# A change to a kernel

A Trainium2 kernel in raw Bass. Each change is traced through the code before it is run; then its result is given, and at the end why.

## The inputs

The reference program's inputs, by name, type and shape:

~~~text
L0_attn_a_x: float32 [4, 1024, 128]
L0_attn_a_Wk: float32 [128, 128]
L0_attn_a_Wq: float32 [128, 128]
L0_attn_a_Wv: float32 [128, 128]
L0_attn_a_Wo: float32 [128, 128]
L0_attn_a_bo: float32 [128]
L0_attn_a_kln_w: float32 [8]
L0_attn_a_kln_b: float32 [8]
L0_attn_a_qln_w: float32 [8]
L0_attn_a_qln_b: float32 [8]
L0_attn_b_ternary_factor_u: float32 [1024, 128]
L0_attn_b_ternary_factor_v: float32 [1024, 128]
L0_ffn_ln1_g: float32 [128]
L0_ffn_ln1_b: float32 [128]
L0_ffn_attn_w: float32 [128, 128]
L0_ffn_ln2_g: float32 [128]
L0_ffn_ln2_b: float32 [128]
L0_ffn_gate_w: float32 [8, 128]
L0_ffn_gate_proj: float32 [8, 512, 128]
L0_ffn_up_proj: float32 [8, 512, 128]
L0_ffn_down_proj: float32 [8, 128, 512]
~~~

## The kernel

This version passes the check below. Parts that the changes do not touch are left out, as marked.

~~~python
from contextlib import ExitStack
import concourse.bass as bass
from concourse import mybir
F32 = mybir.dt.float32
F32R = mybir.dt.float32r
BF16 = mybir.dt.bfloat16
U32 = mybir.dt.uint32
I32 = mybir.dt.int32
ALU = mybir.AluOpType
ACT = mybir.ActivationFunctionType
AX = mybir.AxisListType
P = 128
BATCH, SEQ, DIM = 4, 1024, 128
TILES = SEQ // P
ALL = BATCH * TILES
HALF = 512
# ... lines 17 to 24 left out
EXPERTS, INTER = 8, 512
# ... lines 26 to 28 left out
TOP = 2
UNROLL = 8
HALVES = 2
FULL_NB = TOP * ALL // HALVES - (EXPERTS - 1)
HALF_NB = TOP * ALL // HALVES + EXPERTS - 1
NB = TOP * ALL + EXPERTS - 1
RING = 4
ROW = DIM + 2
DUMP = TOP * ALL * P
CLEARED = range(0, NB, RING)
def scattered_by(blocks, i):
    return 16 * len(range(i, blocks, RING))
# ... lines 41 to 49 left out
def row_moments(dve, link, stats, mean, spread, work, tiles, spread_twice=None):
    even, odd = stats[:, 0:tiles, 1], stats[:, 0:tiles, 4]
    link(dve.tensor_tensor(mean, even, odd, ALU.add))
    link(dve.tensor_tensor(work, even, odd, ALU.subtract))
    link(dve.scalar_tensor_tensor(out=work, in0=work, scalar=0.25, in1=work, op0=ALU.mult, op1=ALU.mult))
    link(dve.tensor_tensor(spread, stats[:, 0:tiles, 2], stats[:, 0:tiles, 5], ALU.add))
    link(dve.scalar_tensor_tensor(out=spread, in0=spread, scalar=1.0 / DIM, in1=work, op0=ALU.mult, op1=ALU.add))
    link(dve.tensor_scalar(mean, mean, 0.5, None, ALU.mult))
    if spread_twice is not None:
        link(dve.tensor_scalar(spread_twice, spread, 1.0 + EPS, EPS * EPS, ALU.mult, ALU.add))
    return dve.tensor_scalar(spread, spread, EPS, None, ALU.add)
MOMENT_LINKS = 6
def half_columns(a):
    n = ALL // HALVES
    return slice(a * n, (a + 1) * n), slice(2 * a * n, (2 * a + 1) * n), slice((2 * a + 1) * n, (2 * a + 2) * n)
def half_moments(dve, link, k, a):
    mine, plain, twice = half_columns(a)
    return row_moments(dve, link, k["stats"][:, mine, :], k["x_mean"][:, mine], k["x_dev"][:, plain], k["x_work"][:, :],
                       ALL // HALVES, k["x_dev"][:, twice])
def half_deviations(act, k, a):
    _, plain, twice = half_columns(a)
    both = k["x_dev"][:, plain.start:twice.stop]
    return act.activation(both, both, ACT.Sqrt)
def half_scales(dve, link, k, a):
    mine, plain, twice = half_columns(a)
    both = slice(plain.start, twice.stop)
    link(dve.reciprocal(k["x_rstd"][:, both], k["x_dev"][:, both]))
    return dve.scalar_tensor_tensor(out=k["x_away"][:, mine], in0=k["x_mean"][:, mine], scalar=-1.0, in1=k["x_rstd"][:, twice],
                                    op0=ALU.mult, op1=ALU.mult)
# ... lines 79 to 86 stand in the diff
            while numbers:
                n = 1
                while n < len(numbers) and numbers[n] == numbers[0] + n:
                    n += 1
                pool.sem_clear(range(numbers[0], numbers[0] + n))
                del numbers[:n]
def setup_phase(nc, d, k):
    with ExitStack() as ctx, ExitStack() as phase:
        def sb(name, shape, dt=F32):
            return ctx.enter_context(nc.sbuf_tensor(name, shape, dt))
        sems = []
        def sem(name):
            sems.append(ctx.enter_context(nc.semaphore(name)))
            return sems[-1]
        small_raw = sb("small_raw", [P, 2, DIM])
        row_twice = sb("row_twice", [P, 1])
        vec_row = sb("vec_row", [1, 4 * HD + DIM])
        ones_row = sb("ones_row", [1, P])
        vec_rows = ctx.enter_context(nc.psum_tensor("vec_rows", [P, HALF], F32))
        small_turned = ctx.enter_context(nc.psum_tensor("small_turned", [P, HALF], F32))
        row_numbers = ctx.enter_context(nc.psum_tensor("row_numbers", [P, HALF], F32))
# ... lines 108 to 115 left out
        block = phase.enter_context(nc.Block())
        @block.sync
        def _(sp):
            sp.dma_start(k["x"][:, 0:TILES * DIM].rearrange("p (n e) -> p n e", e=DIM),
                         d["x"][0].rearrange("(n p) e -> p n e", p=P)).then_inc(x_in, 16)
            for i, name in enumerate(("qln_w", "qln_b", "kln_w", "kln_b")):
# ... lines 122 to 124 left out
            for i, name in enumerate(("Wq", "Wk", "Wv")):
# ... lines 126 to 129 left out
            for i, name in enumerate(("ln1_g", "ln1_b", "ln2_g", "ln2_b")):
# ... lines 131 to 134 left out
        @block.scalar
# ... lines 136 to 139 left out
        @block.gpsimd
# ... lines 141 to 158 left out
        @block.vector
# ... lines 160 to 185 left out
        @block.tensor
# ... lines 187 to 199 left out
        phase.close()
        clear_semaphores(nc, sems)
def attention_phase(nc, d, k):
# ... lines 203 to 210 left out
    with ExitStack() as ctx, ExitStack() as phase:
        def sb(name, shape, dt=F32):
            return ctx.enter_context(nc.sbuf_tensor(name, shape, dt))
        sems = []
        def sem(name):
            sems.append(ctx.enter_context(nc.semaphore(name)))
            return sems[-1]
        stats, mean, spread, work, dev, rstd = (sb(n, [P, TILES, 6] if n == "a_stats" else [P, TILES]) for n in
# ... lines 219 to 239 left out
        banks = [ctx.enter_context(nc.psum_tensor(f"a_bank{i}", [P, HALF], F32)) for i in range(RINGS)]
        o_acc = ctx.enter_context(nc.psum_tensor("a_o_acc", [P, SEQ], F32))
        x_in, rows_clear, link_sem, var_ready, dev_ready, z_ready, stack_ready, shift_ready = (
# ... lines 243 to 249 left out
        block = phase.enter_context(nc.Block())
# ... lines 251 to 264 left out
        def max_units():
            for qt in range(TILES):
                w = (qt + 1) * P
                for part, (k0, k1) in enumerate(((0, min(w, HALF)), (HALF, w)) if w > HALF else ((0, w),)):
# ... lines 269 to 273 left out
        LAST_OF = [max(i for i, s in enumerate(SCORES) if s[0] == j) for j in range(TILES)]
        DIAGONAL = {max(i for i, s in enumerate(SCORES) if s[0] == j and s[3] == j * P): j for j in range(TILES)}
        FIRST_HIGH = min(i for i, s in enumerate(SCORES) if s[3] == HALF)
# ... lines 277 to 284 left out
        def sequence(g, prev, prep, follows):
            first_stack = 4 if g == GROUPS - 1 else 0
            begin, end, made = PLACE[first_stack + 4], 36, 0
            for i in range(SCORE_UNITS):
# ... lines 289 to 291 left out
                for step in [s for s, at in enumerate(PLACE) if at == i]:
# ... lines 293 to 313 left out
                for step in [s for s, at in enumerate(PLACE) if at == i]:
# ... lines 315 to 320 left out
                    if prep and g == 1:
                        if step < 3:
                            yield ("token_stats", "token_dev", "token_norm")[step], 0
# ... lines 324 to 369 left out
        @block.sync
        def _(sp):
            for nb in range(1, BATCH):
                sp.dma_start(k["x"][:, nb * TILES * DIM:(nb + 1) * TILES * DIM].rearrange("p (n e) -> p n e", e=DIM),
                             d["x"][nb].rearrange("(n p) e -> p n e", p=P)).then_inc(x_in, 16)
            def clear_sent(name):
                for n in CLEARED:
                    m = min(RING, NB - n)
# ... lines 378 to 393 left out
            clear_sent("f1")
# ... lines 395 to 397 left out
            for b in range(BATCH - 1):
# ... lines 399 to 401 left out
            u = Units(BATCH - 1, UNITS_BEFORE)
# ... lines 403 to 405 left out
        @block.tensor
        def _(pe):
            def turn_tiles(u, src, tiles, *made):
                out = u.next()
                u.wait_empty(pe, *made)
                for i, t in enumerate(tiles):
# ... lines 412 to 418 left out
            def turn_z(u, nb, tiles):
                pe.wait_ge(z_ready, nb + 1)
                return turn_tiles(u, lambda t: z[:, t, :], tiles)
# ... lines 422 to 473 left out
            def project_out(u, n, turned):
                out = u.next()
                u.wait_empty(pe, turned)
                for i, t in enumerate(tiles_of(n)):
# ... lines 478 to 512 left out
            z_made = {tiles[0]: turn_z(u, 0, tiles) for tiles in OPENING_TILES}
# ... lines 514 to 524 left out
            for b in range(BATCH - 1):
# ... lines 526 to 532 left out
            b, u = BATCH - 1, Units(BATCH - 1, UNITS_BEFORE)
# ... lines 534 to 538 left out
            normed = [turn_out(u, GROUPS * BATCH - 1, n) for n in range(HALVES_OF)]
# ... lines 540 to 542 left out
        @block.scalar
        def _(act):
            def token_dev(nb):
                act.wait_ge(var_ready, 2 * nb + 1)
                act.activation(dev[:, :], spread[:, :], ACT.Sqrt).then_inc(dev_ready, 1)
            def first_head_dev():
                act.wait_ge(first_var, 1)
                act.activation(qk_dev[:, :, :, 0:GROUP], qk_var[:, :, :, 0:GROUP], ACT.Sqrt).then_inc(first_dev, 1)
            def head_dev(nb, heads=slice(0, HEADS)):
                act.wait_ge(var_ready, 2 * nb + 2)
                act.activation(qk_dev[:, :, :, heads], qk_var[:, :, :, heads], ACT.Sqrt).then_inc(dev_ready, 1)
            def empty_z(u, tiles):
                src = u.next()
                u.wait_full(act)
                act.copy(zT[:, tiles[0] * P:(tiles[-1] + 1) * P], src[:, 0:len(tiles) * P]).then_inc(u.free(), 1)
# ... lines 558 to 605 left out
            for tiles in OPENING_TILES:
                empty_z(u, tiles)
# ... lines 608 to 617 left out
            for b in range(BATCH - 1):
# ... lines 619 to 623 left out
            b, u = BATCH - 1, Units(BATCH - 1, UNITS_BEFORE)
            for g in (1, 2, 3):
                group(u, b, g, True, False, g < GROUPS - 1)
            empty_out(GROUPS * BATCH - 1)
# ... lines 628 to 632 left out
        @block.gpsimd
        def _(pool):
# ... lines 635 to 698 left out
            for b in range(BATCH - 1):
# ... lines 700 to 704 left out
            b, u = BATCH - 1, Units(BATCH - 1, UNITS_BEFORE)
            for g in (1, 2, 3):
                group(u, b, g, True, False, g < GROUPS - 1)
        @block.vector
        def _(dve):
            flat_stats = k["stats"][:, :, :].rearrange("p t s -> p (t s)")
            def x_tile(nb, t):
                return k["x"][:, ds((nb * TILES + t) * DIM, DIM)]
            def token_stats(link, nb):
                if not (isinstance(nb, int) and nb == 0):
                    dve.wait_ge(x_in, 16 * (BATCH - 1))
                for t in range(TILES):
                    ins = dve.bn_stats(stats[:, t, :], x_tile(nb, t))
                link(ins)
                row_moments(dve, link, stats, mean[:, :], spread[:, :], work[:, :], TILES).then_inc(var_ready, 1)
            def token_norm(link, nb):
                dve.wait_ge(dev_ready, 2 * nb + 1)
                link(dve.reciprocal(rstd[:, :], dev[:, :]))
                for t in range(TILES):
                    ins = dve.tensor_scalar(z[:, t, :], x_tile(nb, t), mean[:, t:t + 1], rstd[:, t:t + 1], ALU.subtract, ALU.mult)
                ins.then_inc(z_ready, 1)
            def square_sums(link, nb, heads=slice(0, HEADS)):
# ... lines 727 to 731 left out
                dve.tensor_scalar(var, var, 1.0 / HD, EPS, ALU.mult, ALU.add).then_inc(var_ready, 1)
            def head_rstd(nb, heads=slice(0, HEADS)):
                dve.wait_ge(dev_ready, 2 * nb + 2)
                dve.reciprocal(qk_rstd[:, :, :, heads], qk_dev[:, :, :, heads]).then_inc(rstd_ready, 1)
            def first_group(u, link):
# ... lines 737 to 750 left out
                link(dve.reciprocal(qk_rstd[:, :, :, heads], qk_dev[:, :, :, heads]))
# ... lines 752 to 787 left out
            def normalise(u, link, g, n):
# ... lines 789 to 792 left out
                link(dve.reciprocal(o_den[:, mine, :], o[:, :, :, HD]))
# ... lines 794 to 807 left out
            def out_stats(b, n):
                for t in range(2 * n, 2 * n + 2):
                    ins = dve.bn_stats(flat_stats[:, ds((b * TILES + t) * 6, 6)], x_tile(b, t))
                if b == BATCH // HALVES - 1 and n == TILES // 2 - 1:
# ... lines 812 to 816 left out
            def group(u, link, b, g, prev, prep, follows):
                ahead, projected = (g + 1) % GROUPS, []
                for what, n in sequence(g, prev, prep, follows):
# ... lines 820 to 837 left out
                    elif what == "token_stats":
                        token_stats(link, b + 1)
# ... lines 840 to 846 left out
            token_stats(link, 0)
# ... lines 848 to 864 left out
            for b in range(BATCH - 1):
# ... lines 866 to 870 left out
            b = BATCH - 1
# ... lines 872 to 882 left out
        phase.close()
        clear_semaphores(nc, sems)
def moe_phase(nc, d, k, name, first_time, out_dram=None):
    GROUPS_ALL = ALL // GTOK
    HALF_GROUPS = GROUPS_ALL // HALVES
# ... lines 888 to 892 left out
    HALF_TILES = ALL // HALVES
    FLAT = HALF_TILES * EXPERTS
    SENT = TOP * HALF_TILES
# ... lines 896 to 899 left out
    with ExitStack() as ctx, ExitStack() as phase:
        def sb(n, shape, dt=F32):
            return ctx.enter_context(nc.sbuf_tensor(f"{name}_{n}", shape, dt))
        sems = []
        def sem(n):
            sems.append(ctx.enter_context(nc.semaphore(f"{name}_{n}")))
            return sems[-1]
        def pair(n):
            return [ctx.enter_context(nc.psum_tensor(f"{name}_{n}{i}", [P, HALF], F32)) for i in range(2)]
        LAST = ALL - TILES
        mean2, work2, spread2, dev2, rstd2 = (sb(n, [P, HALF_TILES]) for n in ("mean2", "work2", "spread2", "dev2", "rstd2"))
        h = sb("h", [P, ALL * DIM])
        y_away = sb("y_away", [P, HALF_TILES])
        norm_all = sb("norm_all", [P, ALL, ROW])
        logits, pick, other, chosen = (sb(n, [P, ALL, EXPERTS]) for n in ("logits", "pick", "other", "chosen"))
        count0, count1, place = (sb(n, [P, HALF_TILES, EXPERTS]) for n in ("count0", "count1", "place"))
# ... lines 916 to 921 left out
        beyond, places_of = sb("beyond", [P, HALF_TILES, EXPERTS]), sb("places_of", [P, TOP, HALF_TILES, EXPERTS])
        at_block = sb("at_block", [P, NB, ZONES * EXPERTS])
        expert_sum, zone, code_of = sb("expert_sum", [P, NB]), sb("zone", [P, NB]), sb("code_of", [P, NB])
        expert_of = sb("expert_of", [1, NB], I32)
# ... lines 926 to 939 left out
        y_rows = [sb(f"y_rows{i}", [P, DIM]) for i in range(RING)]
        sent_rows, back_rows = k["sent_rows", name], k["back_rows"]
        landing = [h[:, :], norm_all[:, :, :].rearrange("p t e -> p (t e)")]
        norm, normT = inner, silu
        gate, up, out = pair("gate"), pair("up"), pair("out")
        inner_turn = out
        t_turn, y_ps = (ctx.enter_context(nc.psum_tensor(f"{name}_{n}", [P, HALF], F32)) for n in ("t_turn", "y_ps"))
        tally = [t_turn, y_ps]
        raw_in = [sem(f"raw_in{i}") for i in range(RAWS)]
        weight_full, weight_hi, weight_free, down_taken = (
            sem(n) for n in ("weight_full", "weight_hi", "weight_free", "down_taken"))
        link_sem, stats_done, var_ready, dev_ready, scale_ready = (
            sem(n) for n in ("link", "stats_done", "var_ready", "dev_ready", "scale_ready"))
        last_stats, y_part, late_y_done = (sem(n) for n in ("last_stats", "y_part", "late_y_done"))
        y_done, norm_ready, turn_full, normT_ready, product_full, product_free = (
            sem(n) for n in ("y_done", "norm_ready", "turn_full", "normT_ready", "product_full", "product_free"))
        norm_kept, gap_ready, ratio_ready = (sem(n) for n in ("norm_kept", "gap_ready", "ratio_ready"))
# ... lines 957 to 964 stand in the diff
            sem(n) for n in ("t_turned", "t32_ready", "goes_ready", "t_hi_ready", "t_lo_ready", "gate_full", "up_full",
                             "inner_turned", "y_full", "y_ready"))
        silu_ready, inner_ready, innerT_ready = (
            [sem(f"{n}{i}") for i in range(2)] for n in ("silu_ready", "inner_ready", "innerT_ready"))
        landed = [sem(f"landed{g}") for g in range(GROUPS_ALL)]
        first_added, token_done = sem("first_added"), sem("token_done")
        out_stored = sem("out_stored")
        weights_kept, weights_in = sem("weights_kept"), sem("weights_in")
        prepared = [*w_hi, *w_lo, w_down]
        PIECES = 2
        PIECE = UNITS * P // PIECES
        KEPT = UNITS * P // HALF
        factors_in, factors_scaled, factors_turned, factors_kept = (
# ... lines 978 to 984 stand in the diff
            e, mat = divmod(c - DOWNS, 2)
            return e, mat, slice(e * INTER, (e + 1) * INTER)
        def beside(a, turn_no, g):
            if not (a and first_time):
                return range(0)
            at = DOWNS + 2 * (turn_no * HALF_GROUPS + g)
            return range(at, at + 2)
        def groups(a):
            return range(a * HALF_GROUPS, (a + 1) * HALF_GROUPS)
        def step_of(a, turn_no, g):
            return (2 * a + turn_no) * HALF_GROUPS + g - a * HALF_GROUPS
        def tiles(a):
            return slice(a * HALF_TILES, (a + 1) * HALF_TILES)
        @block.sync
        def _(sp):
            if not first_time:
                for i, w in enumerate(prepared):
# ... lines 1002 to 1004 left out
            for c in range(CHUNKS if first_time else 0):
# ... lines 1006 to 1020 left out
            def kept_by(n):
                return KEPT * len(prepared) * (n - UNROLL) // (NB - UNROLL)
            def bring_back(a):
                sp.wait_ge(x_summed, SUM_PARTS)
                for i, s in enumerate(scattered):
                    sp.wait_ge(s, scattered_by((HALF_NB, NB)[a], i))
                rows = back_rows[0:DUMP, :].rearrange("(t p n) e -> p t n e", p=P, n=TOP)
                for g in range(HALF_GROUPS):
                    at = a * HALF_TILES + g * GTOK
                    sp.dma_start(landing[a][:, g * TOP * COLS:(g + 1) * TOP * COLS].rearrange("p (t n e) -> p t n e", n=TOP, e=DIM),
                                 rows[:, at:at + GTOK, :, :]).then_inc(landed[a * HALF_GROUPS + g], 16)
            if first_time:
                sp.wait_ge(weight_full, CHUNKS)
                for rows, src in ((slice(0, RANK), "u"), (slice(RANK, P), "v")):
                    sp.dma_start(factors[rows], d[src].rearrange("(c r) z -> r c z", r=RANK)).then_inc(factors_in, 16)
            sp.wait_ge(sent[0], 16 * SENT)
            for n in range(UNROLL):
                load(n)
            if first_time:
                sp.wait_ge(weight_free, CHUNKS - DOWNS)
                sp.wait_ge(down_taken, DOWNS)
            for n in range(UNROLL, NB):
                if n == FULL_NB:
                    sp.wait_ge(sent[1], 16 * SENT)
                sp.wait_ge(goes_ready, n - UNROLL + 1)
                load(n)
                if first_time:
                    for piece in range(kept_by(n), kept_by(n + 1)):
                        keep_weights(piece)
                if n == BACK_AFTER:
# ... lines 1051 to 1056 stand in the diff
                sp.wait_ge(token_done, GTOK * (g + 1))
                sp.dma_start(rows[:, g * GTOK:(g + 1) * GTOK, :], x[:, g * GTOK:(g + 1) * GTOK, :]).then_inc(out_stored, 16)
            if out_dram is not None:
                for g in groups(0):
                    store(g)
            if out_dram is not None:
                bring_back(1)
                for g in groups(1):
                    store(g)
                sp.wait_ge(out_stored, 16 * GROUPS_ALL)
        @block.tensor
        def _(pe):
            def turn_weight(c):
                pe.wait_ge(raw_in[c % RAWS], 16 * (c // RAWS + 1))
                if c >= DOWNS + 2:
                    pe.wait_ge(weight_free, c - 1 - DOWNS)
                elif c >= 2:
# ... lines 1074 to 1077 left out
            def head(a, turn_no):
# ... lines 1079 to 1094 left out
                for i, g in enumerate(mine):
# ... lines 1096 to 1107 left out
            def count(a):
                pe.wait_ge(chosen_ready, a + 1)
                flat = chosen[:, tiles(a), :].rearrange("p t e -> p (t e)")
# ... lines 1111 to 1115 left out
            if first_time:
# ... lines 1117 to 1119 left out
            if first_time:
# ... lines 1121 to 1125 left out
            if first_time:
# ... lines 1127 to 1167 left out
            for b in range(NB):
# ... lines 1169 to 1173 left out
                if b + 1 < NB:
# ... lines 1175 to 1183 left out
                if b + 1 < NB:
                    experts[b + 1] = expert(b + 1)
            for b in (NB - 2, NB - 1):
                turn_inner(b)
                down(b - 1, experts.pop(b - 1))
            down(NB - 1, experts.pop(NB - 1))
        @block.scalar
        def _(act):
            def normalise(g):
                a = g // HALF_GROUPS
                twice = half_columns(a)[2].start - a * HALF_TILES
# ... lines 1195 to 1197 left out
                for t in range(GTOK):
                    at = g * GTOK + t
                    ins = act.activation(norm[g % 2][:, t * DIM:(t + 1) * DIM], k["x"][:, at * DIM:(at + 1) * DIM], ACT.Identity,
                                         bias=k["x_away"][:, at:at + 1], scale=k["x_rstd"][:, twice + at:twice + at + 1])
                ins.then_inc(norm_ready, 1)
            def plain_rows(g):
                plain = half_columns(1)[1].start - HALF_TILES
                for t in range(g * GTOK, (g + 1) * GTOK):
                    ins = act.activation(h[:, t * DIM:(t + 1) * DIM], k["x"][:, t * DIM:(t + 1) * DIM], ACT.Identity,
                                         bias=y_away[:, t - HALF_TILES:t - HALF_TILES + 1], scale=k["x_rstd"][:, plain + t:plain + t + 1])
# ... lines 1208 to 1215 left out
            def head(a, turn_no):
                if turn_no:
                    act.wait_ge(var_ready, 1 + 2 * a)
                    act.activation(dev2[:, :], spread2[:, :], ACT.Sqrt).then_inc(dev_ready, 1)
# ... lines 1220 to 1225 left out
                for i, g in enumerate(mine):
                    act.wait_ge(turn_full, step_of(a, turn_no, g) + 1)
                    act.activation(normT[g % 2][:, :], gate[g % 2][:, :], ACT.Identity, bias=k["ln_cols"][:, 2 * turn_no + 1:2 * turn_no + 2],
                                   scale=k["ln_cols"][:, 2 * turn_no:2 * turn_no + 1]).then_inc(normT_ready, 1)
# ... lines 1230 to 1233 left out
                    if turn_no and not a and i == 1:
                        act.wait_ge(var_ready, 2)
                        half_deviations(act, k, 1).then_inc(dev_ready, 1)
# ... lines 1237 to 1240 left out
            if first_time:
# ... lines 1242 to 1245 left out
            if first_time:
                act.wait_ge(factors_in, 32)
                act.activation(k["uv"][:, :], k["uv"][:, :], ACT.Identity, scale=MSG_SCALE).then_inc(factors_scaled, 1)
# ... lines 1249 to 1256 left out
                    act.wait_ge(up_full, b - 1)
                act.copy(t_hi[b % 2][:, :], t32[b % 2][:, :]).then_inc(t_hi_ready, 1)
            def copy_turned(b):
                p = b % 2
                act.wait_ge(inner_turned, b + 1)
                if b >= 2:
                    act.wait_ge(y_full, b - 1)
                act.copy(innerT[p][:, :], inner_turn[p][:, :]).then_inc(innerT_ready[p], 1)
            high_rows(0)
            for b in range(NB):
                p = b % 2
                if b + 1 < NB:
                    high_rows(b + 1)
                act.wait_ge(gate_full, b + 1)
                if b >= 2:
                    act.wait_ge(inner_ready[p], b // 2)
                act.activation(silu[p][:, :], gate[p][:, :], ACT.Silu).then_inc(silu_ready[p], 1)
# ... lines 1274 to 1279 stand in the diff
                return tiles_of_x[:, g * COLS:(g + 1) * COLS].rearrange("p (t e) -> p t e", e=DIM)
            def over_row(column):
                return column.unsqueeze(2).broadcast_to([P, GTOK, DIM])
            def centre(g):
                mine = slice(g * GTOK, (g + 1) * GTOK)
                pool.tensor_tensor(by_tile(h, g), by_tile(k["x"], g), over_row(k["x_mean"][:, mine]), ALU.subtract).then_inc(y_part, 1)
            centre(0)
            for g in range(HALF_GROUPS):
                if g + 1 < HALF_GROUPS:
                    centre(g + 1)
                plain = half_columns(0)[1].start + g * GTOK
                pool.wait_ge(y_part, g + 1)
                pool.tensor_tensor(by_tile(h, g), by_tile(h, g), over_row(k["x_rstd"][:, plain:plain + GTOK]), ALU.mult).then_inc(y_done, 1)
            def send(a, j):
                t, n = a * HALF_TILES + j // TOP, j % TOP
                pool.indirect_dma_start(sent_rows[:, :], bass.IndirectOffsetOnAxis(ap=row_of[:, n, t:t + 1], axis=0),
                                        norm_all[:, t, :], None).then_inc(sent[a], 16)
            def scatter(n):
                pool.wait_ge(y_ready, n + 1)
                pool.indirect_dma_start(back_rows[:, :], bass.IndirectOffsetOnAxis(ap=goes_to[n % UNROLL][:, :], axis=0),
                                        y_rows[n % RING][:, :], None).then_inc(scattered[n % RING], 16)
# ... lines 1301 to 1303 left out
            pool.wait_ge(places_ready, HALVES)
            for j in range(LEAD):
                send(1, j)
            for n in range(NB):
# ... lines 1308 to 1316 left out
        @block.vector
        def _(dve):
# ... lines 1319 to 1322 left out
            flat_stats = k["stats"][:, :, :].rearrange("p t s -> p (t s)")
            def stats_of(src, at):
                return dve.bn_stats(flat_stats[:, ds(at * 6, 6)], src[:, ds(at * DIM, DIM)])
            def group_stats(src, g):
                for t in range(GTOK):
                    ins = stats_of(src, g * GTOK + t)
# ... lines 1329 to 1333 left out
            def first_head(a):
                for i, g in enumerate(groups(a)):
# ... lines 1336 to 1351 left out
                row_moments(dve, link, k["stats"][:, tiles(a), :], mean2[:, :], spread2[:, :], work2[:, :], HALF_TILES).then_inc(var_ready, 1)
                dve.wait_ge(dev_ready, 1 + 2 * a)
                link(dve.reciprocal(rstd2[:, :], dev2[:, :]))
            flat_logits = logits[:, :, :].rearrange("p t e -> p (t e)")
            def second_head(a):
                for i, g in enumerate(groups(a)):
# ... lines 1358 to 1362 left out
                if not a:
                    for t in range(LAST, ALL):
                        ins = stats_of(k["x"], t)
                    ins.then_inc(last_stats, 1)
                    dve.wait_ge(last_stats, 1)
                    half_moments(dve, link, k, 1).then_inc(var_ready, 1)
                for i, g in enumerate(groups(a)):
                    if not a and i == 2:
                        dve.wait_ge(dev_ready, 2)
                        link(half_scales(dve, link, k, 1))
                        mine, plain, _ = half_columns(1)
                        dve.scalar_tensor_tensor(out=y_away[:, :], in0=k["x_mean"][:, mine], scalar=-1.0, in1=k["x_rstd"][:, plain],
# ... lines 1375 to 1381 left out
            def over_experts(column):
                return column.unsqueeze(2).broadcast_to([P, HALF_TILES, EXPERTS])
            def pick_first(dst, values, top, at):
                link(dve.tensor_reduce(top, values, AX.X, ALU.max))
                link(dve.tensor_tensor(dst, values, over_experts(top), ALU.is_equal))
                ranks = rank[:, :].unsqueeze(1).broadcast_to([P, HALF_TILES, EXPERTS])
# ... lines 1388 to 1390 left out
            def route(a):
                mine = tiles(a)
# ... lines 1393 to 1402 left out
                while reach < HALF_TILES:
                    dve.tensor_copy(dst[:, 0:reach, :], src[:, 0:reach, :])
                    link(dve.tensor_tensor(dst[:, reach:, :], src[:, reach:, :], src[:, 0:HALF_TILES - reach, :], ALU.add))
                    src, dst, reach = dst, src, 2 * reach
                counts = src
                rows_of = counts[:, HALF_TILES - 1, :]
# ... lines 1409 to 1428 left out
                def over_tiles(column):
                    return column.unsqueeze(1).broadcast_to([P, HALF_TILES, EXPERTS])
# ... lines 1431 to 1442 left out
                for n, one in enumerate((ours, others)):
# ... lines 1444 to 1454 left out
                bounds = [P, NB, ZONES * EXPERTS]
                numbers = tally[a][:, 2 * FLAT:2 * FLAT + NB].unsqueeze(2).broadcast_to(bounds)
# ... lines 1457 to 1464 left out
            for a in range(HALVES):
                dve.tensor_copy(norm_all[:, tiles(a), DIM], k["sent_to"][:, tiles(a)])
            for a in range(HALVES):
# ... lines 1468 to 1474 left out
            link(dve.reciprocal(share[:, :], share[:, :]))
# ... lines 1476 to 1487 left out
            def result(b):
                dve.wait_ge(y_full, b + 1)
                if b >= RING:
                    dve.wait_ge(scattered[b % RING], 16 * (b // RING))
                dve.tensor_copy(y_rows[b % RING][:, :], y_ps[:, 0:DIM]).then_inc(y_ready, 1)
            def add_choice(a, at, t, n):
# ... lines 1494 to 1496 left out
                dve.scalar_tensor_tensor(out=xs, in0=landing[a][:, ds((TOP * at + n) * DIM, DIM)], scalar=(share, ratio)[n][:, ds(t, 1)],
                                         in1=xs, op0=ALU.mult, op1=ALU.add).then_inc((first_added, token_done)[n], 1)
            def token_stats(t):
                dve.wait_ge(token_done, t + 1)
                stats_of(k["x"], t)
            def add_beside(n):
# ... lines 1503 to 1509 left out
                else:
                    add_choice(0, t + place_in - 1, t + place_in - 1, 1)
                    if first_time and t + place_in >= 2:
                        token_stats(t + place_in - 2)
            rows_in(0)
            for b in range(NB):
                p = b % 2
                if b + 1 < NB:
                    rows_in(b + 1)
                dve.wait_ge(silu_ready[p], b // 2 + 1)
                dve.wait_ge(up_full, b + 1)
                if b >= 2:
                    dve.wait_ge(inner_turned, b - 1)
                dve.tensor_tensor(inner[p][:, :], silu[p][:, :], up[p][:, :], ALU.mult).then_inc(inner_ready[p], 1)
                if b >= 2:
                    result(b - 2)
                if ADDS_FROM <= b < ADDS_FROM + ADDS_PAIR * HALF_TILES // 2:
                    add_beside(b - ADDS_FROM)
# ... lines 1528 to 1534 stand in the diff
                    for n in range(TOP):
# ... lines 1536 to 1542 stand in the diff
    MOVES = 16
    CHANNELS = BATCH * CH
    LATE = ALL // HALVES
    GROUPS_LATE = (ALL - LATE) // GTOK
    ADDING = {(0, 0): 0, (0, 1): 1, (0, CH - 1): 2, (1, 0): 3}
    with ExitStack() as ctx, ExitStack() as phase:
        def sb(n, shape, dt=F32):
            return ctx.enter_context(nc.sbuf_tensor(f"m_{n}", shape, dt))
        sems = []
        def sem(n):
            sems.append(ctx.enter_context(nc.semaphore(f"m_{n}")))
            return sems[-1]
        def ps(n, width):
            return ctx.enter_context(nc.psum_tensor(f"m_{n}", [P, width], F32))
        mean, spread, work, dev, rstd = (sb(n, [P, ALL]) for n in ("mean", "spread", "work", "dev", "rstd"))
        swapped_uv = sb("swapped_uv", [P, CH * DIM])
        z = sb("z", [P, TILES, DIM])
        zT_hi, zT_lo = sb("zT_hi", [P, SEQ], F32R), sb("zT_lo", [P, SEQ], F32R)
# ... lines 1561 to 1571 left out
        msgT = sb("msgT", [P, SEQ])
        landing = [sb(f"landing{i}", [P, GTOK, TOP, DIM]) for i in range(2)]
        f_ps = [ps(f"f_ps{s}", SEQ) for s in range(2)]
        v2_ps, v1_ps = ps("v2_ps", HALF), ps("v1_ps", HALF)
        unit = [ps(f"unit{i}", HALF) for i in range(2)]
        link_sem, var_ready, dev_ready, z_ready, z_full, zT_high, zT_ready = (
            sem(n) for n in ("link", "var_ready", "dev_ready", "z_ready", "z_full", "zT_high", "zT_ready"))
        w_high, w_ready, uv_full, uv_taken, lo_ready, tok_full, tok_taken = (
            sem(n) for n in ("w_high", "w_ready", "uv_full", "uv_taken", "lo_ready", "tok_full", "tok_taken"))
        f_full, sig_ready, p2_done, turn_ready, p1_done = (
            sem(n) for n in ("f_full", "sig_ready", "p2_done", "turn_ready", "p1_done"))
        v2_taken, v1_taken, fin_w_ready, fin_full, msg_added, msg_full, x_added = (
            sem(n) for n in ("v2_taken", "v1_taken", "fin_w_ready", "fin_full", "msg_added", "msg_full", "x_added"))
        factors_swapped, v2_high, v1_high, fin_copied, fin_high = (
            sem(n) for n in ("factors_swapped", "v2_high", "v1_high", "fin_copied", "fin_high"))
        first_added, token_done = sem("first_added"), sem("token_done")
        half_stats, half_var, half_dev = (sem(n) for n in ("half_stats", "half_var", "half_dev"))
# ... lines 1589 to 1594 stand in the diff
        def permuted(tile, h):
            return tile.rearrange("p (s q a) -> p q s a", s=TILES, a=STACK)[:, 2 * h:2 * h + 2, :, :]
        def natural(tile):
            return tile.rearrange("p (q s a) -> p q s a", q=2, a=STACK)
        def tile_of(tile, st):
            return tile[:, st * P:(st + 1) * P]
        def channels(eng, body):
            for b in range(BATCH):
                for c in range(2):
                    body(b, c, b * CH + c, c)
                with eng.Fori(1, CH // 2 - 1) as cc:
                    for p in range(2):
                        body(b, 2 * cc + p, b * CH + 2 * cc + p, p)
                for c in (CH - 2, CH - 1):
                    body(b, c, b * CH + c, c % 2)
        def first(n):
            return isinstance(n, int) and n == 0
# ... lines 1612 to 1615 left out
        @block.sync
        def _(sp):
# ... lines 1618 to 1634 left out
            for i, s in enumerate(scattered):
                sp.wait_ge(s, scattered_by(NB, i))
            for g in range(2):
                bring_back(g)
            def body(b, c, n, p):
                if b == 0 and at(c, CH - 2):
                    sp.wait_ge(token_done, 2 * GTOK)
# ... lines 1642 to 1651 left out
        @block.tensor
        def _(pe):
# ... lines 1654 to 1731 left out
            def turn_message(b):
                pe.wait_ge(msg_added, 2 * (b + 1) * CH)
                for i in range(2):
                    if b + 1 < BATCH:
# ... lines 1736 to 1742 left out
            def body(b, c, n, p):
# ... lines 1744 to 1759 left out
                    by_token(n + 1)
                forces(n, 3, p)
                onto_targets(n, 2, p)
                if not first(n):
                    if final(n):
                        message(n - 1, msg_added, 2 * (n - 2) + 1)
                    else:
                        message(n - 1, tok_taken, 2 * (n + 1) + 1)
                if at(c, CH - 2) and b + 1 < BATCH:
                    turn_z(b + 1)
            channels(pe, body)
            onto_targets(CHANNELS - 1, 3, 1)
            for g in range(2):
                onto_sources(CHANNELS - 1, g, 1)
            message(CHANNELS - 1, msg_added, 2 * (CHANNELS - 2) + 1)
            turn_message(BATCH - 1)
        @block.scalar
# ... lines 1777 to 1785 stand in the diff
                    act.copy(permuted(zT_hi[:, :], i), natural(unit[i][:, :])).then_inc(zT_high, 1)
            def empty_factors(m, p):
                if not first(m):
                    act.wait_ge(lo_ready, m)
                for i in range(2):
                    cols = slice(i * HALF, (i + 1) * HALF)
                    act.wait_ge(uv_full, 2 * m + i + 1)
                    act.copy(uv32[:, cols], unit[i][:, :])
                    act.copy(own_hi[p][:, cols], unit[i][:, :]).then_inc(uv_taken, 1)
            def empty_tokens(m, p):
                for i in range(2):
                    act.wait_ge(tok_full, 2 * m + i + 1)
                    act.copy(tok[p][:, i, :, :].rearrange("p t r -> p (t r)"), unit[i][:, :]).then_inc(tok_taken, 1)
            def sigmoids(n, j):
                act.wait_ge(f_full, 4 * n + j + 1)
                if not (first(n) and j < 2):
                    act.wait_ge(p2_done, 4 * n + j - 1)
# ... lines 1803 to 1817 left out
            def body(b, c, n, p):
                if b == 1 and at(c, CH - 2):
                    deviation(1)
# ... lines 1821 to 1833 left out
                if at(c, CH - 2) and b + 1 < BATCH:
# ... lines 1835 to 1841 left out
        @block.gpsimd
# ... lines 1843 to 1853 left out
                pool.wait_ge(fin_high, n + 1)
                pool.tensor_tensor(fin_lo[:, :, :], fin_w[:, :, :], fin_hi[:, :, :].bitcast(F32), ALU.subtract).then_inc(fin_w_ready, 1)
            low_factors(0, 0)
            pool.wait_ge(factors_swapped, 32)
            def body(b, c, n, p):
                if not first(n):
                    message_weights(n - 1, (c - 1) % CH if isinstance(c, int) else c - 1)
                if not final(n):
                    low_factors(n + 1, 1 - p)
            channels(pool, body)
            message_weights(CHANNELS - 1, CH - 1)
        @block.vector
        def _(dve):
            flat_stats = k["stats"][:, :, :].rearrange("p t s -> p (t s)")
            link = Link(dve, link_sem)
            def moments(i):
                mine = slice(i * LATE, (i + 1) * LATE)
# ... lines 1871 to 1877 stand in the diff
                done = g * GTOK + 2 * i
                for n in range(TOP):
                    for t in range(2):
                        token = LATE + done + t
                        xs = k["x"][:, token * DIM:(token + 1) * DIM]
                        if n:
                            dve.wait_ge(first_added, done + t + 1)
                        dve.scalar_tensor_tensor(out=xs, in0=landing[g % 2][:, 2 * i + t, n, :], scalar=k[("share", "ratio")[n]][:, token:token + 1],
                                                 in1=xs, op0=ALU.mult, op1=ALU.add).then_inc((first_added, token_done)[n], 1)
                for t in range(2):
                    token = LATE + done + t
# ... lines 1889 to 1904 stand in the diff
            def low_z(b):
                for i in range(2):
                    dve.wait_ge(zT_high, 2 * b + i + 1)
                    dve.tensor_tensor(permuted(zT_lo[:, :], i), natural(unit[i][:, :]), permuted(zT_hi[:, :].bitcast(F32), i),
                                      ALU.subtract).then_inc(zT_ready, 1)
            def weights(m, c, p):
                if not (isinstance(m, int) and m < 2):
                    dve.wait_ge(uv_full, 2 * m - 2)
                src = k["uvT"][:, ds(c * P, P)]
                dve.tensor_scalar(w_hi[p][:, :], src, 1.0, None, ALU.mult).then_inc(w_high, 1)
                dve.wait_ge(w_high, m + 1)
                dve.tensor_tensor(w_lo[p][:, :], src, w_hi[p][:, :].bitcast(F32), ALU.subtract).then_inc(w_ready, 1)
            def turn(n, j, s):
                g, q = j // 2, 2 * s + j % 2
                if j % 2 == 0 and s == 0 and not first(n):
                    dve.wait_ge(shuffled[g], 256 * n)
                dve.wait_ge(sig_ready, 8 * n + 2 * j + s + 1)
# ... lines 1922 to 1940 left out
            def add_to_x(b):
# ... lines 1942 to 1945 left out
                if b == BATCH - 1:
# ... lines 1947 to 1950 left out
                if b == BATCH // HALVES - 1:
# ... lines 1952 to 1956 left out
            def body(b, c, n, p):
# ... lines 1958 to 1968 left out
                if not (at(c, CH - 2) or at(c, CH - 1)) or b + 1 < BATCH:
                    weights(n + 2, (c + 2) % CH if isinstance(c, int) else c + 2, p)
                if at(c, CH - 2) and b + 1 < BATCH:
# ... lines 1972 to 1978 left out
                if late is not None:
                    done = add_experts(late, 1)
                    if late == GROUPS_LATE - 1:
                        link(done)
                        moments(1)
# ... lines 1984 to 1987 left out
                if at(c, CH - 2) and b + 1 < BATCH:
# ... lines 1989 to 1998 left out
            add_to_x(BATCH - 1)
        phase.close()
        clear_semaphores(nc, sems)
def hybrid_kernel(nc, d, out):
    def allocate(ctx, k, shapes):
        for name, (shape, dt) in shapes.items():
            k[name] = ctx.enter_context(nc.sbuf_tensor(name, shape, dt))
# ... lines 2006 to 2008 left out
    for name in ("f1", "f2"):
        k["sent_rows", name] = nc.dram_tensor(f"{name}_sent_rows", (NB * P, ROW), F32, kind="Internal").ap()
    with ExitStack() as whole:
        for name in ("f1", "f2"):
            k["sent", name] = [whole.enter_context(nc.semaphore(f"{name}_sent{i}")) for i in range(HALVES)]
            k["scattered", name] = [whole.enter_context(nc.semaphore(f"{name}_scattered{i}")) for i in range(RING)]
        allocate(whole, k, {"x": ([P, ALL * DIM], F32),
                            "stats": ([P, ALL, 6], F32),
                            "ident": ([P, P], F32), "ln_cols": ([P, 4], F32),
                            "attn_wT": ([P, DIM], F32), "gate_wT": ([P, EXPERTS], F32),
                            "x_mean": ([P, ALL], F32), "x_away": ([P, ALL], F32), "x_work": ([P, ALL // HALVES], F32),
                            "x_dev": ([P, 2 * ALL], F32), "x_rstd": ([P, 2 * ALL], F32),
# ... lines 2021 to 2033 left out
        moe_phase(nc, d, k, "f1", True)
# ... lines 2035 to 2042 left out
def kernel(**inputs):
# ... lines 2044 to 2053 left out
    out = nc.dram_tensor("out_0_dram", (BATCH, SEQ, DIM), F32, kind="ExternalOutput").ap()
# ... lines 2055 to 2057 left out
~~~

## The check

Each version is built for the chip and then run in the instruction-level simulator with its race detector on. The run must end, and the outputs must be finite and agree with the reference within bounds. A version can fail by a data race, a semaphore race, a deadlock, NaN or inf, wrong values, a read of memory that it has not written, or a refusal by the build. The simulator fills memory that was never written with NaN and refuses most reads of bytes that still belong to an earlier tile.

## Change 1, to the kernel above

~~~diff
--- before.py
+++ after.py
@@ -79,8 +79,8 @@
 def start_free(eng, *sems):
     for s in sems:
         eng.sem_inc(s, 1)
-def clear_semaphores(nc, sems):
-    with nc.Block() as block:
+def clear_semaphores(nc, sems, drained=True):
+    with nc.Block(no_gpsimd_drain=not drained) as block:
         @block.gpsimd
         def _(pool):
             numbers = sorted(s.num for s in sems)
@@ -957,8 +957,8 @@
         chosen_ready, counts_full, places_ready, table_ready, x_summed = (
             sem(n) for n in ("chosen_ready", "counts_full", "places_ready", "table_ready", "x_summed"))
         sent, scattered = (k[n, name] for n in ("sent", "scattered"))
-        sems.extend(sent)
         if not first_time:
+            sems.extend(sent)
             sems.extend(scattered)
         loaded = [sem(f"loaded{i}") for i in range(UNROLL)]
         t_turned, t32_ready, goes_ready, t_hi_ready, t_lo_ready, gate_full, up_full, inner_turned, y_full, y_ready = (
@@ -978,7 +978,7 @@
             sem(n) for n in ("factors_in", "factors_scaled", "factors_turned", "factors_kept"))
         factor_bank = gate + up
         factors = k["uv"][:, :].rearrange("p (c z) -> p c z", z=DIM)
-        block = phase.enter_context(nc.Block())
+        block = phase.enter_context(nc.Block(no_gpsimd_drain=first_time))
         def chunk(c):
             if c < DOWNS:
                 return c, 2, slice(c * INTER, (c + 1) * INTER)
@@ -1051,6 +1051,8 @@
                     bring_back(0)
             if first_time:
                 sp.wait_ge(weights_kept, 16 * KEPT * len(prepared))
+                for i, s in enumerate(scattered):
+                    sp.wait_ge(s, scattered_by(NB, i))
             def store(g):
                 rows = out_dram.rearrange("b (n p) e -> p (b n) e", p=P)
                 x = k["x"][:, :].rearrange("p (n e) -> p n e", e=DIM)
@@ -1274,6 +1276,9 @@
                 if b:
                     copy_turned(b - 1)
             copy_turned(NB - 1)
+            if first_time:
+                act.wait_ge(var_ready, 4)
+                act.activation(k["x_dev"][:, tiles(0)], k["x_dev"][:, tiles(0)], ACT.Sqrt).then_inc(dev_ready, 1)
         @block.gpsimd
         def _(pool):
             def by_tile(tiles_of_x, g):
@@ -1528,7 +1533,12 @@
             for b in (NB - 2, NB - 1):
                 result(b)
             if first_time:
-                token_stats(HALF_TILES - 1)
+                dve.wait_ge(token_done, HALF_TILES)
+                link(stats_of(k["x"], HALF_TILES - 1))
+                row_moments(dve, link, k["stats"][:, tiles(0), :], k["x_mean"][:, tiles(0)], k["x_dev"][:, tiles(0)], k["x_work"][:, :],
+                            HALF_TILES).then_inc(var_ready, 1)
+                dve.wait_ge(dev_ready, 4)
+                dve.reciprocal(k["x_rstd"][:, tiles(0)], k["x_dev"][:, tiles(0)])
             if not first_time:
                 for g in groups(1):
                     dve.wait_ge(landed[g], 16)
@@ -1536,7 +1546,7 @@
                         for t in range(g * GTOK, (g + 1) * GTOK):
                             add_choice(1, t - HALF_TILES, t, n)
         phase.close()
-        clear_semaphores(nc, sems)
+        clear_semaphores(nc, sems, not first_time)
 def message_phase(nc, k):
     PAIRS = TILES // 2
     SIDE = TILES // 2
@@ -1589,6 +1599,7 @@
         landed = [sem(f"landed{i}") for i in range(2)]
         scattered = k["scattered", "f1"]
         sems.extend(scattered)
+        sems.extend(k["sent", "f1"])
         swapped = [sem(f"swapped{i}") for i in range(2)]
         shuffled = [sem(f"shuffled{g}") for g in range(2)]
         block = phase.enter_context(nc.Block())
@@ -1777,9 +1788,8 @@
         def _(act):
             def deviation(i):
                 mine = slice(i * LATE, (i + 1) * LATE)
-                act.wait_ge(var_ready, i + 1)
+                act.wait_ge(var_ready, i)
                 act.activation(dev[:, mine], spread[:, mine], ACT.Sqrt).then_inc(dev_ready, 1)
-            deviation(0)
             def high_z(b):
                 for i in range(2):
                     act.wait_ge(z_full, 2 * b + i + 1)
@@ -1871,7 +1881,7 @@
                 row_moments(dve, link, k["stats"][:, mine, :], mean[:, mine], spread[:, mine], work[:, mine], LATE).then_inc(var_ready, 1)
             def scale(i):
                 mine = slice(i * LATE, (i + 1) * LATE)
-                dve.wait_ge(dev_ready, i + 1)
+                dve.wait_ge(dev_ready, i)
                 link(dve.reciprocal(rstd[:, mine], dev[:, mine]))
             def add_experts(g, i):
                 dve.wait_ge(landed[g % 2], 16 * (g // 2 + 1))
@@ -1889,16 +1899,15 @@
                     dve.wait_ge(token_done, done + t + 1)
                     ins = dve.bn_stats(flat_stats[:, token * 6:(token + 1) * 6], k["x"][:, token * DIM:(token + 1) * DIM])
                 return ins
-            moments(0)
-            scale(0)
             def normalise(b):
                 if b == BATCH // HALVES:
                     scale(1)
                 if b:
                     dve.wait_ge(z_full, 2 * b)
+                means, rstds = (k["x_mean"], k["x_rstd"]) if b < BATCH // HALVES else (mean, rstd)
                 for t in range(TILES):
                     n = b * TILES + t
-                    ins = dve.tensor_scalar(z[:, t, :], k["x"][:, n * DIM:(n + 1) * DIM], mean[:, n:n + 1], rstd[:, n:n + 1],
+                    ins = dve.tensor_scalar(z[:, t, :], k["x"][:, n * DIM:(n + 1) * DIM], means[:, n:n + 1], rstds[:, n:n + 1],
                                             ALU.subtract, ALU.mult)
                     if t % 4 == 3:
                         ins.then_inc(z_ready, 1)
~~~

### Trace

1. Hunks in order.
 - `clear_semaphores` gains `drained`, and its block becomes `Block(no_gpsimd_drain=not drained)`.
 - f1 no longer puts its two `sent` semaphores in `sems`; f2 still clears its own.
 - The moe block gets `no_gpsimd_drain=first_time`.
 - SP in f1 waits on four `scattered` semaphores after `weights_kept`.
 - ACT in f1 ends with a Sqrt over `k["x_dev"][:, 0:16]`, between `var_ready` 4 and an increment of `dev_ready`.
 - DVE in f1 ends with moments into `x_mean`, `x_dev` and `x_work`, then a reciprocal into `x_rstd[:, 0:16]`.
 - f1 clears its semaphores undrained.
 - The message phase adds f1's `sent` to its clears.
 - Its `deviation` and `scale` wait for `i` instead of `i + 1`; `deviation(0)`, `moments(0)` and `scale(0)` are gone.
 - `normalise` reads `k["x_mean"]` and `k["x_rstd"]` for b of 0 and 1.

2. Column map. ALL = 32 and HALF_TILES = 16. `half_columns(0)` gives mine 0:16, plain 0:16, twice 16:32; `half_columns(1)` gives 16:32, 32:48, 48:64. Therefore `x_rstd[:, tiles(0)]` is exactly half 0's plain area, and `x_rstd[:, n]` with n from 0 to 15 in `normalise` reads those same columns. `x_work` is [P, 16], which matches the width.

3. Does `var_ready` reach 4 only through the new increment? In f1, `second_head(0)`'s side gives 1 by `row_moments(...).then_inc(var_ready, 1)`, and `half_moments(dve, link, k, 1)` gives 2. For a = 1, ACT waits `1 + 2 * a` = 3, supplied by the second `row_moments`. The tail gives 4. All come from DVE in order, so a wait for 4 has one meaning.

4. `dev_ready` likewise: ACT's `dev2` Sqrt gives 1, `half_deviations(act, k, 1)` gives 2, and `dev2` for a = 1 gives 3. The new Sqrt makes 4, and DVE waits for 4. The earlier waits for 1, 2 and 3 keep their sources.

5. Could the tail handshake hang? DVE reaches it after `result(NB - 1)`. ACT reaches it after `copy_turned(NB - 1)`, which PE needs before that `y_full`. ACT's last wait needs only DVE's moments, and those need `token_done` 16, the value the removed `token_stats(15)` also awaited. Nothing PE or Pool does depends on the tail. There is no cycle.

6. Are DVE's own dependences covered? The DRAIN does not make same-engine read-after-write safe, by the Trainium skill's VectorE page. The last bn_stats is inside `link(...)`, and earlier bn_stats on the in-order engine precede it. Each step in `row_moments` is linked, and its returned add carries `var_ready`. Mean is last written by a linked multiply. ACT reads `x_dev` only after 4; the reciprocal reads it only after `dev_ready` 4. Operands are SBUF fp32 and legal.

7. Who still reads the overwritten columns in f1? Pool's `centre(g)` reads `x_mean[:, mine]`, and its multiply reads `x_rstd[:, plain...]`; the multiply increments `y_done`. These build h for half 0, whose statistics DVE must take before routing, and the tail is 71 blocks later. The exact `y_done` waits are in left-out lines. The existing adds into x for half 0 also follow `centre`'s reads of x. ACT's `normalise` reads `x_away` and columns from `twice` = 16, outside the written range; `plain_rows` reads from 32. No overlap is found.

8. Values: the message phase formerly took moments of `stats[:, 0:16]` with DIM and EPS from the same helper. The tail calls it on the same statistics after the same last bn_stats, with no `spread_twice`. So the numbers are identical.

9. Pool without a drain: what may be in flight at f1's end? The visible sends and scatters carry `sent` and `scattered`. SP waits for `sent[0]` before loads and `sent[1]` at `n == FULL_NB`. The new loop waits `scattered_by(71, i)`, giving 288, 288, 288 and 272 for i = 0..3. Scatter n uses ring slot `n % RING`, so 18, 18, 18 and 17 scatters meet those totals. The DMA page says the full increment means all data has landed, so `y_rows` and `goes_to` are no longer read. Pool's visible tensor ops feed `y_part` and `y_done`. Lines 1301 to 1303 and 1308 to 1316 are left out.

10. Could the new SP wait stall the scatters? At that point SP has issued all loads through NB - 1 and every weight copy. Scatters need `y_ready`, produced by DVE from `y_full`. SP owes them nothing further.

11. Undrained clears: `sem_clear` now covers f1's local semaphores, incremented by DVE, ACT, PE, by DMAs from SP, and by Pool's tensor ops. The `sent` and `scattered` semaphores, which Pool's DMAs raise, are excluded from this clear. `sent` is allocated in `whole`, so its number is not reused; the message phase adds it beside `scattered` and clears it with the default drain. f2 uses a separate pair. The remaining dependence is that a Block keeps its engine barrier when only the Pool drain is dropped; the parameter's name says so, and the Trainium skill does not say.

12. `x_rstd` crosses into the message phase with no increment on the final reciprocal. Before the change, the unsignalled last bn_stats of f1 was read by `moments(0)` over the same two block ends. Only the Pool drain differs now, and DVE's end of block is untouched, so this crossing rests on the block's DVE drain and barrier.

13. Message counts: the only `moments` call left visible is `moments(1)`, at `late == GROUPS_LATE - 1`, channel (1, 0); it makes `var_ready` 1. `deviation(1)` at (1, CH - 2) waits 1 and makes `dev_ready` 1; `scale(1)` in `normalise(2)` waits 1. With `deviation(0)`, `moments(0)` and `scale(0)` all removed, no visible wait is orphaned. `mean` and `rstd` for 0:16 are now unwritten, and `normalise` reads them only from n = 16 on.

14. Are `x_mean` and `x_rstd` for 0:16 rewritten before `normalise(1)`? The candidate is f2's preparation in `add_to_x`, under `b == BATCH // HALVES - 1`, which is batch 1 finished. `normalise(1)` must precede batch 1's forces, so it comes first on the same DVE queue. The body of that branch is left out. Batch 2 already uses `mean` and `rstd`.

15. Weighing: counts, columns and values agree. The riskiest new access is `normalise(0)` reading `k["x_rstd"]` just after f1; `dve.wait_ge(dev_ready, 4)` orders its production, and the block end orders the read. The second risk is the missing Pool drain, closed by `sp.wait_ge(s, scattered_by(NB, i))` and by moving the `sent` clear. What remains is doubt about the builder's undrained block and hidden Pool lines. The forecast is a pass.

Verdict before the run: it passes the check (chance of passing: 83 in 100).

### Result

The version passed the check. It also gave the right result on a Trainium2 chip.

## Why change 1 passed

A near version failed with a semaphore race:

~~~text
SemaphoreRace: Pool (I-17690) drains, which waits for semaphore $101  to reach 512, the software DGE's count for the DMAs it queued on it, but the semaphore is at 0 after being decremented or cleared by Pool (I-17679) without a dma_reset: on hardware Pool is still waiting (dma_reset the semaphore before clearing it).
~~~

From that version to this one:

~~~diff
--- before.py
+++ after.py
@@ -80,6 +80,6 @@
     for s in sems:
         eng.sem_inc(s, 1)
-def clear_semaphores(nc, sems):
-    with nc.Block() as block:
+def clear_semaphores(nc, sems, drained=True):
+    with nc.Block(no_gpsimd_drain=not drained) as block:
         @block.gpsimd
         def _(pool):
@@ -958,6 +958,6 @@
             sem(n) for n in ("chosen_ready", "counts_full", "places_ready", "table_ready", "x_summed"))
         sent, scattered = (k[n, name] for n in ("sent", "scattered"))
-        sems.extend(sent)
         if not first_time:
+            sems.extend(sent)
             sems.extend(scattered)
         loaded = [sem(f"loaded{i}") for i in range(UNROLL)]
@@ -1547,5 +1547,5 @@
                             add_choice(1, t - HALF_TILES, t, n)
         phase.close()
-        clear_semaphores(nc, sems)
+        clear_semaphores(nc, sems, not first_time)
 def message_phase(nc, k):
     PAIRS = TILES // 2
@@ -1600,4 +1600,5 @@
         scattered = k["scattered", "f1"]
         sems.extend(scattered)
+        sems.extend(k["sent", "f1"])
         swapped = [sem(f"swapped{i}") for i in range(2)]
         shuffled = [sem(f"shuffled{g}") for g in range(2)]
~~~

The easiest break is Pool's software-DGE accounting. With `Block(no_gpsimd_drain=first_time)`, f1's main block ends without a Pool drain, so Pool still holds a queued count for each DMA semaphore. The rule comes from the message: a Pool drain waits for the DGE's count, and clearing that semaphore beforehand without a `dma_reset` leaves the drain waiting.

In the near version `sems.extend(sent)` stood outside the `if`, and `clear_semaphores` opened a plain `nc.Block()`. Pool therefore cleared `sent`, then drained. The message's 512 is 16 × SENT = 16 × 32, so $101 is likely one of f1's two `sent` semaphores, found at 0.

Here `sent` joins the list only under `if not first_time:`. Both f1 `sent` semaphores stay at 512 and `scattered` stays at its totals. `clear_semaphores(nc, sems, not first_time)` also omits the drain in the clearing block. The message phase's ordinary `nc.Block()` drains with those counts intact, and only afterwards are `scattered` and `k["sent", "f1"]` cleared. The older kernel was protected because its main f1 block drained before the clear. Keeping the drained clear with `sent` deferred would likely also work; not run.

The trace in hindsight. The forecast was right. Step 11 decided it, with `sent` kept out of f1's undrained clear and deferred to the message phase; step 15 repeats this. Neither states the mechanism, a later Pool drain that still expects 512.

Step 3 is false in "`second_head(0)`'s side gives 1": that `row_moments` is printed before `def second_head`, which supplies only the 2 by `half_moments`. The values 1 to 4 stand.

The scatter totals 288, 288, 288 and 272 recount correctly. Steps 7, 9 and 14 rest partly on left-out lines, and steps 11 and 12 guess at the barrier of an undrained block. The run settles these for the simulator; the chip run gave the right result but does not prove the ordering.

To carry over. When a change drops the Pool drain from a block that issued software-DGE DMAs, find the next Pool drain and check that no semaphore of those DMAs is cleared before it without a `dma_reset`.
